# A change to a kernel

A Trainium2 kernel in raw Bass for eight cores. Each change is traced through the code before it is run; then its result is given, and at the end why.

## The inputs

From the reference program:

~~~python
kernel_name = 'mk_sandwich_d1_jaxref_r8_811da1'
~~~

The reference program's inputs, by name, type and shape, before any split over the cores:

~~~text
L0_attn_x: float32 [4, 1024, 128]
L0_attn_w_attn: float32 [384, 128]
L0_attn_b_attn: float32 [384]
L0_attn_w_proj: float32 [128, 128]
L0_attn_b_proj: float32 [128]
L0_attn_w_assign: float32 [64, 128]
L0_ffn_ln1_g: float32 [128]
L0_ffn_ln1_b: float32 [128]
L0_ffn_w_qkv: float32 [128, 384]
L0_ffn_b_qkv: float32 [384]
L0_ffn_w_o: float32 [128, 128]
L0_ffn_b_o: float32 [128]
L0_ffn_ln2_g: float32 [128]
L0_ffn_ln2_b: float32 [128]
L0_ffn_gate_w: float32 [128, 8]
L0_ffn_gate_b: float32 [8]
L0_ffn_W1: float32 [8, 128, 512]
L0_ffn_b1: float32 [8, 512]
L0_ffn_W2: float32 [8, 512, 128]
L0_ffn_b2: float32 [8, 128]
~~~

## The kernel

This version passes the check below. Parts that the changes do not touch are left out, as marked.

~~~python
import struct
from typing import Callable
from dataclasses import dataclass
import concourse.bass as bass
from concourse import mybir
from contextlib import ExitStack
P = 128
B, T, C = 4, 1024, 128
CORES = 8
OWN = B * T // CORES
H, D = 16, 8
HG, J = 4, 4
# ... lines 13 to 20 left out
PARTS = 3
PAIRS = [(1, 3), (1, 2), (1, 1), (2, 1), (3, 1), (2, 2)]
ROWS = len(PAIRS) * D
KROWS = ROWS + PARTS
MASKS = 64
# ... lines 26 to 28 left out
TABS = 8 + GS + 2 * KSPAN + NCL + NOCT
# ... lines 30 to 44 left out
class Chain:
    def __init__(self, eng, sem):
        self.eng, self.sem, self.n = eng, sem, 0
    def __call__(self, ins):
        self.n += 1
        ins.then_inc(self.sem, 1)
        self.eng.wait_ge(self.sem, self.n)
class Buffers:
    pass
def program(nc, A, out):
    ctx = ExitStack()
    v = Buffers()
    with ctx:
        def sb(name, shape, dt=fp32):
            return ctx.enter_context(nc.sbuf_tensor(name, shape, dt))
        v.sem = lambda name: ctx.enter_context(nc.semaphore(name))
        dram = lambda name, shape: nc.dram_tensor(name, shape, bf16, kind="Internal").ap()
        v.q1_dram, v.k1_dram = (dram(f"{n}_parts1", [2, PARTS, D, H, 512]) for n in "qk")
        v.c1_dram = dram("c_parts1", [PARTS, D, H, NCL])
        v.q2_dram, v.k2_dram = (dram(f"{n}_parts2", [H * D, len(PAIRS), w]) for n, w in (("q", OWN), ("k", T)))
        v.ps = ctx.enter_context(nc.psum_tensor("ps", [P, 8, 512], fp32))
        v.ident, v.identb = sb("ident", [P, P]), sb("identb", [P, P], bf16)
# ... lines 67 to 69 left out
        v.hT = sb("hT", [P, T])
        v.Qst = sb("Qst", [P, 2, HG, J, 512], bf16)
        v.Kst = sb("Kst", [P, HG, J, TK], bf16)
        v.K2 = v.Qst[:, 0, :, :, :].rearrange("p g j n -> p g (j n)").rearrange("p g (j n) -> p g j n", j=2)
        v.Q2 = sb("Q2", [P, HG, 2 * OWN], bf16)
        v.Vst = sb("Vst", [P, NT, H, HW])
        v.Vcl = sb("Vcl", [P, H // 2, 2 * HW])
        work = sb("work", [P, 2 * (T + TK) + PARTS * (T + TK) // 2])
# ... lines 78 to 81 left out
        v.QF, v.QR, v.KF, v.KR = (carve(w) for w in (T, T, TK, TK))
        v.Qp = carve(PARTS * T // 2).bitcast(bf16).rearrange("p (a n) -> p a n", a=PARTS)
        v.Kp = carve(PARTS * TK // 2).bitcast(bf16).rearrange("p (a n) -> p a n", a=PARTS)
        place[0] = 0
        v.ring = [carve(512) for _ in range(8)]
        v.Osb = [carve(512) for _ in range(2)]
        v.rec = carve(4 * J)
        v.hid = v.ring
        v.w1, v.w2 = sb("w1", [P, 3 * C]), sb("w2", [P, 3 * C])
        v.wp, v.wo = sb("wp", [P, C]), sb("wo", [P, C])
        v.bprow, v.borow = sb("bprow", [P, C]), sb("borow", [P, C])
        v.W1, v.W2 = sb("W1", [P, E, DFF]), sb("W2", [P, E, FC, C])
        v.b1T = sb("b1T", [P, E, FC])
        v.b2b = sb("b2b", [P, E, C])
        v.gw, v.gbrow, v.iota = sb("gw", [P, E]), sb("gbrow", [P, E]), sb("iota", [P, E])
        tabs = sb("tabs", [P, TABS])
        place[0] = 0
        def table(n):
            place[0] += n
            return tabs[:, place[0] - n:place[0]]
        v.tabs = tabs
        v.cols, v.qtab, v.ktab, v.ctab, v.ind = (table(n) for n in (8, GS, 2 * KSPAN, NCL, NOCT))
        (v.BQ1, v.BK1, v.BQ2, v.BK2, v.G1, v.B1, v.G2, v.B2) = range(8)
        v.bvrow = sb("bvrow", [P, 2, C])
        v.eps = sb("eps", [P, 1])
        v.stat, v.mv = sb("stat", [P, NT, 6]), sb("mv", [P, NT, 2])
# ... lines 108 to 113 stand in the diff
        v.Mpart = [sb(f"Mpart{i}", [P, PARTS * J * 4], bf16) for i in range(2)]
        v.MT = [sb(f"MT{i}", [PARTS * J * 4, P], bf16) for i in range(2)]
        v.was = sb("was", [P, NT, C])
        v.Y = v.was
        v.GL, v.red = sb("GL", [P, 6, NOWN, E]), sb("red", [P, 7, NOWN])
        v.EW = sb("EW", [P, NOWN, E])
        v.late = v.sem("late_loaded")
        v.experts_in = v.sem("experts_loaded")
        v.mask_loaded, v.maxima_set = v.sem("masks_loaded"), v.sem("maxima_rows_loaded")
        v.masked0, v.masked = v.sem("first_masks_copied"), v.sem("masks_copied")
        v.q_stored, v.k_stored = ([v.sem(f"{n}_parts_half{h}_stored") for h in range(2)] for n in "qk")
        v.c_stored, v.c_loaded = v.sem("cluster_parts_stored"), v.sem("cluster_parts_loaded")
# ... lines 126 to 132 stand in the diff
            @block.sync
            def _(sp):
                for stage in stages:
                    stage.sync(sp)
            @block.scalar
            def _(act):
# ... lines 139 to 141 left out
            def _(pool):
# ... lines 143 to 145 left out
            def _(dve):
# ... lines 147 to 149 left out
            def _(pe):
# ... lines 151 to 161 left out
def row_stats(dve, chain, v, src, n):
    for t in range(n):
        last = dve.bn_stats(v.stat[:, t, :], src(t))
    chain(last)
    for t in range(n):
        last = dve.bn_aggr(v.mv[:, t, :], v.stat[:, t, :])
# ... lines 168 to 179 stand in the diff
    cols = lambda n: slice(n * 512, n * 512 + 512)
    KC = v.KF[:, T:TK]
    ready = v.parts_ready
    grouped = lambda ap: ap.rearrange("p (g s) -> p g s", s=GS)
    flat = lambda ap: ap.rearrange("p g j n -> p (g j) n")
    def sync(sp):
        rows = A["x"].rearrange("(t p) c -> p t c", p=P)
        for n in range(2):
            sp.dma_start(v.X[:, n * 4:n * 4 + 4, :], rows[:, n * 4:n * 4 + 4, :]).then_inc(S[f"x{n}"], 16)
        sp.dma_start(v.ident[:, :], A["c_ident"]).then_inc(S["ident"], 16)
        sp.dma_start(v.w1[:, :], A["w_qkv1"]).then_inc(S["w1"], 16)
        sp.dma_start(v.was[:, :, :], A["w_assign"].rearrange("(t p) c -> p t c", p=P)).then_inc(S["was"], 16)
        sp.dma_start(v.tabs[:, :], A["c_tabs"]).then_inc(S["tabs"], 16)
        sp.dma_start(v.Qst[0:MASKS, 0, 0, 0, :], qm[:, cols(0)]).then_inc(v.mask_loaded, 16)
        sp.dma_start(v.Kst[0:MASKS, 0, 0, :], km).then_inc(v.mask_loaded, 16)
        sp.dma_start(v.Qst[0:MASKS, 1, 0, 0, :], qm[:, cols(1)]).then_inc(v.mask_loaded, 16)
        sp.dma_start(v.Qst[MAX0:MAX1].rearrange("p h g j n -> p (h g j n)"), A["c_zeros"].bitcast(bf16))          .then_inc(v.maxima_set, 16)
        sp.dma_start(v.Kst[MAX0:MAX1].rearrange("p g j n -> p (g j n)"), A["c_ones"].bitcast(bf16)).then_inc(v.maxima_set, 16)
        sp.dma_start(v.bvrow[:, 0, :], A["b_v1"].partition_broadcast(P)).then_inc(S["bv"], 16)
        store(sp, 0)
    def store(eng, n):
        for a in range(PARTS):
            eng.wait_ge(ready["q", a], n + 1)
            eng.dma_start(v.q1_dram[n, a].rearrange("d h n -> h d n"), v.Qp[:, a, cols(n)]).then_inc(v.q_stored[n], 16)
            eng.wait_ge(ready["k", a], n + 1)
            eng.dma_start(v.k1_dram[n, a].rearrange("d h n -> h d n"), v.Kp[:, a, cols(n)]).then_inc(v.k_stored[n], 16)
    def copy_query_masks(act, g):
        first = 0 if g else 1
        act.activation(v.Qst[0:MASKS, 0, g, first:J], over(v.Qst[0:MASKS, 0, 0, 0, :], J - first), ACT.Copy)
    def copy_key_masks(act, g):
        first = 0 if g else 1
        act.activation(v.Kst[0:MASKS, g, first:J].bitcast(fp32), over(v.Kst[0:MASKS, 0, 0, :].bitcast(fp32), J - first),
                       ACT.Copy).then_inc(v.masked0, 1)
    def scalar(act):
        for n in range(2):
            act.wait_ge(S["aggr"], n + 1)
            act.activation(v.small[:, 0, n * 4:n * 4 + 4], v.mv[:, n * 4:n * 4 + 4, 1], ACT.Sqrt,
                           bias=v.eps[:, 0:1]).then_inc(S["root"], 1)
            if n:
                act.activation(v.small[:, 7, 0:1], v.eps[:, 0:1], ACT.Exp)
            act.wait_ge(S["turned"], n + 1)
            act.activation(v.hT[:, cols(n)], v.ps[:, n, :], ACT.Copy).then_inc(S["hT"], 1)
        act.wait_ge(v.mask_loaded, 48)
        copy_query_masks(act, 0)
        for n in range(2):
            act.wait_ge(S["qf"], n + 1)
            act.activation(v.Qp[:, 0, cols(n)], v.QF[:, cols(n)], ACT.Copy).then_inc(ready["q", 0], 1)
            act.wait_ge(S["kf"], n + 1)
            act.activation(v.Kp[:, 0, cols(n)], v.KF[:, cols(n)], ACT.Copy).then_inc(ready["k", 0], 1)
            if n == 0:
                act.wait_ge(S["shifted"], 1)
                act.activation(v.wT[:, :], v.sm[:, :], ACT.Exp).then_inc(S["ex"], 1)
                copy_key_masks(act, 0)
            else:
                act.wait_ge(S["cx_ps"], 1)
                act.activation(v.cxT[:, :].rearrange("p (a c) -> p a c", a=2), over(v.ps[:, 1, 0:NCL], 2), ACT.Copy)\
                   .then_inc(S["cx"], 1)
            act.wait_ge(S["qr"], n + 1)
            act.activation(v.Qp[:, 1, cols(n)], v.QR[:, cols(n)], ACT.Copy).then_inc(ready["q", 1], 1)
            act.wait_ge(S["kr"], n + 1)
            act.activation(v.Kp[:, 1, cols(n)], v.KR[:, cols(n)], ACT.Copy).then_inc(ready["k", 1], 1)
        for a in range(PARTS):
            act.wait_ge(v.kc_ready, a + 1)
            act.dma_start(v.c1_dram[a].rearrange("d h n -> h d n"), v.Kp[:, a, T:TK]).then_inc(v.c_stored, 16)
# ... lines 244 to 249 stand in the diff
        chain(pool.memset(v.Vcl[:, :, :], 0.0))
        chain(pool.memset(v.Vst[:, :, :, D:D + 1], 1.0))
        chain(pool.memset(v.Vcl[0:64, :, D:D + 1], 1.0))
# ... lines 253 to 272 stand in the diff
            dve.wait_ge(S[f"x{n}"], 16)
            for t in half:
                last = dve.bn_stats(v.stat[:, t, :], v.X[:, t, :])
            chain(last)
            for t in half:
                last = dve.bn_aggr(v.mv[:, t, :], v.stat[:, t, :])
            last.then_inc(S["aggr"], 1)
            dve.wait_ge(S["root"], n + 1)
            chain(dve.reciprocal(v.small[:, 1, n * 4:n * 4 + 4], v.small[:, 0, n * 4:n * 4 + 4]))
            for t in half:
                dve.tensor_scalar(v.XN[:, t, :], v.X[:, t, :], v.mv[:, t, 0:1], v.small[:, 1, t:t + 1],
                                  ALU.subtract, ALU.mult).then_inc(S["norm"], 1)
        dve.wait_ge(S["was"], 16)
        dve.wait_ge(S["norm"], NT)
        chain(dve.tensor_tensor(v.was[:, :, :], v.was[:, :, :], v.XN[:, :, :], ALU.mult))
        dve.tensor_reduce(v.lg[:, :], v.was[:, :, :], AX.X, ALU.add).then_inc(S["lg"], 1)
        def value_q(n):
            dve.wait_ge(S["q_ps"], n + 1)
            dve.scalar_tensor_tensor(grouped(v.QF[:, cols(n)]), grouped(v.ps[:, 2 + n, :]), v.cols[:, v.BQ1:v.BQ1 + 1],
                                     over(v.qtab, NG // 2), ALU.add, ALU.mult).then_inc(S["qf"], 1)
        def value_k(n):
            dve.wait_ge(S["k_ps"], n + 1)
            dve.scalar_tensor_tensor(grouped(v.KF[:, cols(n)]), grouped(v.ps[:, 4 + n, :]), v.cols[:, v.BK1:v.BK1 + 1],
                                     sliding(v.ktab, n * KSPAN, NG // 2, NCPG, GS), ALU.add, ALU.mult).then_inc(S["kf"], 1)
        def rest_q(n):
            dve.wait_ge(ready["q", 0], n + 1)
            dve.wait_ge(S["qf"], n + 1)
            dve.tensor_tensor(v.QR[:, cols(n)], v.QF[:, cols(n)], v.Qp[:, 0, cols(n)], ALU.subtract).then_inc(S["qr"], 1)
        def rest_k(n):
            dve.wait_ge(ready["k", 0], n + 1)
            dve.wait_ge(S["kf"], n + 1)
            dve.tensor_tensor(v.KR[:, cols(n)], v.KF[:, cols(n)], v.Kp[:, 0, cols(n)], ALU.subtract).then_inc(S["kr"], 1)
        def last_q(n):
            dve.wait_ge(ready["q", 1], n + 1)
            dve.wait_ge(S["qr"], n + 1)
            dve.tensor_tensor(v.Qp[:, 2, cols(n)], v.QR[:, cols(n)], v.Qp[:, 1, cols(n)], ALU.subtract)\
               .then_inc(ready["q", 2], 1)
        def last_k(n):
            dve.wait_ge(ready["k", 1], n + 1)
            dve.wait_ge(S["kr"], n + 1)
            dve.tensor_tensor(v.Kp[:, 2, cols(n)], v.KR[:, cols(n)], v.Kp[:, 1, cols(n)], ALU.subtract)\
               .then_inc(ready["k", 2], 1)
        dve.wait_ge(S["tabs"], 16)
# ... lines 316 to 321 left out
        dve.tensor_tensor(sm, lgT, over(v.sm2[:, 0, :], NTPC, 2), ALU.subtract).then_inc(S["shifted"], 1)
# ... lines 323 to 339 left out
        chain(dve.scalar_tensor_tensor(KC, v.ps[:, 4, 0:NCL], v.cols[:, v.BK1:v.BK1 + 1], v.ctab, ALU.add, ALU.mult))
        kc = lambda part: v.Kp[:, part, T:TK]
        dve.tensor_copy(kc(0), KC).then_inc(v.kc_ready, 1)
        dve.wait_ge(v.kc_ready, 1)
        chain(dve.tensor_tensor(v.KR[:, T:TK], KC, kc(0), ALU.subtract))
        dve.tensor_copy(kc(1), v.KR[:, T:TK]).then_inc(v.kc_ready, 1)
        dve.wait_ge(v.kc_ready, 2)
        dve.tensor_tensor(kc(2), v.KR[:, T:TK], kc(1), ALU.subtract).then_inc(v.kc_ready, 1)
        last_q(1)
        last_k(1)
        dve.wait_ge(S["ident"], 16)
        dve.tensor_copy(v.identb[:, :], v.ident[:, :])
        dve.wait_ge(S["bv"], 16)
        dve.wait_ge(S["v_ps"], 1)
        dve.wait_ge(S["const"], 5)
        dve.tensor_tensor(v.Vst[:, :, :, 0:D], bank(v, 6).rearrange("p (t h d) -> p t h d", t=NT, h=H),
                          over(v.bvrow[:, 0, :].rearrange("p (h d) -> p h d", h=H), NT), ALU.add)
        for i in range(2):
            rows = slice(64 * i, 64 * i + 64)
            pairs = lambda ap: ap.rearrange("p (k i d) -> p k i d", i=2, d=D)[:, :, i, :]
            last = dve.tensor_tensor(v.Vcl[rows, :, HW * i:HW * i + D], pairs(v.ps[rows, 4, P:2 * P]),
# ... lines 361 to 366 stand in the diff
                pe.wait_ge(S["norm"], t + 1)
                last = pe.transpose(v.ps[:, n, t % 4 * C:t % 4 * C + C], v.XN[:, t, :], v.ident[:, :])
            last.then_inc(S["turned"], 1)
            if n:
                pe.wait_ge(S["lg"], 1)
                pe.transpose(v.ps[0:NT, 0, 0:P], v.lg[:, :], v.ident[:, :]).then_inc(S["lgT"], 1)
            pe.wait_ge(S["w1"], 16)
            pe.wait_ge(S["hT"], n + 1)
            pe.matmul(v.ps[:, 2 + n, :], v.w1[:, 0:C], v.hT[:, cols(n)], start=True, stop=True).then_inc(S["q_ps"], 1)
            pe.matmul(v.ps[:, 4 + n, :], v.w1[:, C:2 * C], v.hT[:, cols(n)], start=True, stop=True).then_inc(S["k_ps"], 1)
        for t in range(NT):
            last = pe.matmul(v.ps[:, 6 + t // 4, t % 4 * C:t % 4 * C + C], v.hT[:, t * P:t * P + P],
                             v.w1[:, 2 * C:3 * C], start=True, stop=True)
        last.then_inc(S["v_ps"], 1)
        pe.wait_ge(S["wT"], 1)
        pe.transpose(v.ps[:, 0, 2 * P:2 * P + NT], v.sm[:, :], v.ident[0:NT, 0:NT]).then_inc(S["wback"], 1)
        pe.wait_ge(S["aw"], 1)
        for t in range(NT):
            at = t * NOCT
            last = pe.matmul(v.ps[:, 1, at:at + NOCT], v.XN[:, t, :], v.Aw[:, at:at + NOCT], start=True, stop=True)
        last.then_inc(S["cx_ps"], 1)
        pe.wait_ge(S["kf"], 1)
# ... lines 389 to 394 stand in the diff
def stacked_rows(row, n):
    return slice(MASKS + row * D, MASKS + (row + n) * D)
def load_queries(eng, v, h, gs, sem):
    for row, a, n in Q_STACK:
        src = v.q1_dram[h, a:a + n, :, gs.start * J:gs.stop * J, :].rearrange("a d j n -> (a d) (j n)")
        eng.dma_start(v.Qst[stacked_rows(row, n), h, gs].rearrange("p g j n -> p (g j n)"), src).then_inc(sem, 16)
def load_keys(eng, v, h, gs, sem):
    for row, a, n in K_STACK:
        src = v.k1_dram[h, a:a + n, :, gs.start * J:gs.stop * J, :].rearrange("a d j n -> (a d) j n")
        eng.dma_start(v.Kst[stacked_rows(row, n), gs, :, h * 512:h * 512 + 512].rearrange("p g j n -> p (g j) n"),
                      src).then_inc(sem, 16)
def load_clusters(eng, v):
    for row, a, n in K_STACK:
        eng.dma_start(v.Kst[stacked_rows(row, n), :, :, T:TK].rearrange("p g j n -> p (g j) n"),
                      v.c1_dram[a:a + n].rearrange("a d h n -> (a d) h n")).then_inc(v.c_loaded, 16)
def store_part(eng, dram, side, a, src):
    at = [i for i, pair in enumerate(PAIRS) if pair[side] == a + 1]
    step = at[1] - at[0] if len(at) > 1 else 1
# ... lines 413 to 424 stand in the diff
            (v.bprow[:, :], A["b_proj"].partition_broadcast(P)), (v.borow[:, :], A["b_o"].partition_broadcast(P)),
            (v.gw[:, :], A["gate_w"]),
            (v.gbrow[:, :], A["gate_b"].partition_broadcast(P)), (v.iota[:, :], A["c_iota"]),
            (v.b1T[:, :, :], A["b1T"]), (v.b2b[:, :, :].rearrange("p e c -> p (e c)"), A["b2"].partition_broadcast(P))]
def expert_loads(A, v):
    return [(v.W1[:, :, :], A["W1"].rearrange("e p f -> p e f")),
            (v.W2[:, :, :, :].rearrange("p e f c -> p (e f) c"), A["W2"].rearrange("e (f p) c -> p (e f) c", p=P))]
def attend1(A, v):
    S = {n: v.sem(f"a1_{n}") for n in (
        "s1_full", "s1_free", "chain", "split", "turn", "mt", "rows0", "rows1", "s2_full", "exp", "av", "osb",
        "over", "normed")}
    UNITS = 2 * HG
    QU = T // 2
    TILES = QU // P
    M = J * TILES
# ... lines 440 to 448 left out
    place = lambda u: (u % HG, u // HG)
    def order():
        steps, waiting, due = [], [], []
        pieces = 0
        def look_ahead(want, c=0):
            nonlocal pieces
            while pieces < min(want, UNITS * PIECES):
# ... lines 456 to 461 left out
                if pieces == UNITS * PIECES:
                    due.append((c + LAST_TURN_AFTER, "turn", UNITS - 1, 0))
# ... lines 464 to 471 left out
        for c in range(UNITS * CHUNKS):
# ... lines 473 to 480 left out
                    steps.append(event[1:])
        values(len(waiting))
        steps.extend(event[1:] for event in sorted(due))
        return steps
    STEPS = order()
# ... lines 486 to 491 stand in the diff
        sp.wait_ge(v.k_stored[0], 16 * PARTS)
        load_keys(sp, v, 0, slice(0, 1), v.k_loaded[0])
        load_queries(sp, v, 0, slice(1, HG), v.q_loaded[1])
        sp.wait_ge(v.c_stored, 16 * PARTS)
        load_clusters(sp, v)
        load_keys(sp, v, 0, slice(1, HG), v.k_loaded[1])
        for u in range(UNITS):
            g, h = place(u)
# ... lines 500 to 511 stand in the diff
        for s in range(SLOTS):
            sp.wait_ge(S[f"rows{s}"], 16 * (UNITS // SLOTS))
    def spare_bank(pe, turned, overs):
        for sem, n in (("mt", turned), ("normed", overs)):
            if n:
                pe.wait_ge(S[sem], n)
    def tensor(pe):
        n1 = n2 = turned = overs = 0
        for kind, u, k in STEPS:
            g, h = place(u)
            Q, K = v.Qst[0:MAX1, h, g], v.Kst[0:MAX1, g]
            if kind == "piece":
                if k == 0:
                    pe.wait_ge(v.q_loaded[2 if h else min(g, 1)], 16 * len(Q_STACK))
# ... lines 526 to 535 stand in the diff
                q0, k0 = k * P, h * 512 + k * P
                for j in range(J):
                    at = j % 2 * (P + NCL)
                    pe.matmul(banks[:, j // 2, at:at + P], Q[:, j, q0:q0 + P], K[:, j, k0:k0 + P],
                              start=True, stop=True)
                    last = pe.matmul(banks[:, j // 2, at + P:at + P + NCL], Q[:, j, q0:q0 + P],
                                     K[:, j, T:TK], start=True, stop=True)
                last.then_inc(S["s1_full"], 1)
                n1 += 1
            elif kind == "turn":
                pe.wait_ge(S["split"], u + 1)
                spare_bank(pe, turned, overs)
                pe.transpose(v.ps[0:PARTS * M, 7, 0:P // 2].bitcast(bf16), v.Mpart[u % SLOTS][:, 0:PARTS * M],
                             v.identb[:, :])\
                  .then_inc(S["turn"], 1)
                turned += 1
            elif kind == "chunk":
                if k == 0:
                    pe.wait_ge(S[f"rows{u % SLOTS}"], 16 * (u // SLOTS + 1))
# ... lines 555 to 557 left out
                if k < 2:
                    for i in range(2):
                        last = pe.matmul(o[64 * i:64 * i + 64, :], K[:, 2 * k + i, T:TK],
                                         Q[:, 2 * k + i, :], start=True, stop=True)
                else:
                    q0, k0 = (k - 2) * P, h * 512 + (k - 2) * P
                    for j in range(J):
                        last = pe.matmul(o[:, j * P:j * P + P], K[:, j, k0:k0 + P], Q[:, j, q0:q0 + P],
# ... lines 566 to 591 left out
    def vector(dve):
        chain = Chain(dve, S["chain"])
        n1 = 0
        for kind, u, k in STEPS:
            s = u % SLOTS
            if kind == "piece":
# ... lines 598 to 605 left out
                if k == PIECES - 1:
# ... lines 607 to 612 left out
                    dve.tensor_tensor(part[2], r, part[1], ALU.subtract).then_inc(S["split"], 1)
            elif kind == "turn":
                if u >= SLOTS:
                    dve.wait_ge(S[f"rows{s}"], 16 * (u // SLOTS))
                dve.wait_ge(S["turn"], u + 1)
                dve.tensor_copy(v.MT[s][0:PARTS * M, :], v.ps[0:PARTS * M, 7, 0:P // 2].bitcast(bf16))\
                   .then_inc(S["mt"], 1)
            elif kind == "over":
                g, h = place(u)
                dve.wait_ge(S["over"], u + 1)
                heads = v.ps[:, 7, 0:QU].rearrange("p (t j r) -> p t j r", t=TILES, j=J)
                chain(dve.reciprocal(v.rec[:, 0:M], v.ps[:, 7, 0:QU].rearrange("p (n r) -> p n r", r=HW)[:, :, D]))
                att = v.XN[:, h * TILES:h * TILES + TILES, g * J * D:(g + 1) * J * D]
                dve.tensor_tensor(att.rearrange("p t (j d) -> p t j d", j=J), heads[:, :, :, 0:D],
                                  over(v.rec[:, 0:M].rearrange("p (t j) -> p t j", j=J), D, 3), ALU.mult)\
                   .then_inc(S["normed"], 1)
    def scalar(act):
        n = 0
        for kind, u, k in STEPS:
# ... lines 632 to 638 left out
            elif kind == "copy":
# ... lines 640 to 642 left out
                act.activation(v.Osb[u % 2][:, 0:QU], v.ps[:, 6, 0:QU], ACT.Copy).then_inc(S["osb"], 1)
    return Stage(sync, scalar, nothing, vector, tensor)
def attend2(A, v):
    S = {n: v.sem(f"a2_{n}") for n in (
        "slot_full", "slot_free", "chain", "chain_pool", "joined", "split", "rows0", "rows1", "s2_full", "exp", "av", "osb")}
    cuts = [(128, 128, 128, 128)] + [(256, 256)] * (HG - 2) + [(256, 128, 128)]
    spans = [(g, sum(cuts[g][:i]), cuts[g][i]) for g in range(HG) for i in range(len(cuts[g]))]
# ... lines 650 to 657 stand in the diff
    TURN_AFTER, OVER_AFTER = 3, 1
    LAG, GROUP = 2, 2
    RING, BANKS = len(v.ring), 3
    SLOTS = 2
    def order():
        steps, waiting, due = [], [], []
        pieces = [(u, k) for u in range(UNITS) for k in range(pieces_of(u))]
        fills = [(u, k) for u in range(UNITS) for k in range(steps_of(u))]
        done = 0
        start = [sum(steps_of(w) for w in range(u)) for u in range(UNITS)]
        want = [max(sum(pieces_of(w) for w in range(u + 1)) for u in range(UNITS) if max(0, start[u] - LEAD) <= c)
# ... lines 669 to 684 left out
        for c, (u, k) in enumerate(fills):
# ... lines 686 to 690 left out
            steps.append(("fill", u, k))
# ... lines 692 to 706 left out
        steps.extend(("over", w, 0) for at, w in overs)
        return steps
    STEPS = order()
    slots = [(kind, u) for kind, u, k in STEPS if kind in ("piece", "turn", "over")]
    turned, normed = ([slots.index((kind, u)) + 1 for u in range(UNITS)] for kind in ("turn", "over"))
# ... lines 712 to 737 stand in the diff
                sp.dma_start(*heavy[u - 1]).then_inc(v.experts_in, 16)
        for s in range(SLOTS):
            sp.wait_ge(S[f"rows{s}"], sent[s])
    slot = lambda n: v.ps[:, n % 2 * 2:n % 2 * 2 + 2, :]
    rows_in = lambda u: 32 * (u // SLOTS + 1)
    def tensor(pe):
# ... lines 744 to 748 left out
        for kind, u, k in STEPS:
            g, q0, nq = spans[u]
            Q, K = stack(u), v.K2[:, g]
            if kind == "piece":
                if k == 0:
                    pe.wait_ge(v.stacked2[g], loads_of(g))
                banks = free_slot()
                t, jp, half = k // 4, k // 2 % 2, k % 2
                for i in range(2):
                    rows = slice(64 * i, 64 * i + KROWS)
                    last = pe.matmul(banks[:, i, :], Q[rows, jp, t * P:t * P + P],
                                     K[rows, jp, half * 512:half * 512 + 512], start=True, stop=True)
                last.then_inc(S["slot_full"], 1)
                n1 += 1
            elif kind == "turn":
                R = PARTS * 4 * tiles(u)
                pe.wait_ge(S["split"], u + 1)
# ... lines 766 to 769 left out
            elif kind == "fill":
                if k == 0:
                    pe.wait_ge(S[f"rows{u % SLOTS}"], rows_in(u))
# ... lines 773 to 775 left out
                for a in range(keys(u)):
                    for i in range(2):
                        rows = slice(64 * i, 64 * i + KROWS)
# ... lines 779 to 802 left out
    def vector(dve):
        chain = Chain(dve, S["chain"])
        n1 = 0
        for kind, u, k in STEPS:
            s = u % SLOTS
            g, q0, nq = spans[u]
# ... lines 809 to 812 left out
            if kind == "piece":
                t, jp, half = k // 4, k // 2 % 2, k % 2
# ... lines 815 to 819 left out
                if k == pieces_of(u) - 1:
                    M = 4 * tiles(u)
                    dve.wait_ge(S["slot_free"], n1)
                    if u >= SLOTS:
                        dve.wait_ge(S["split"], u - SLOTS + 1)
                    dve.tensor_tensor(v.Mneg[s][:, 0:M], v.Mhalf[s][:, 0, 0:M], v.Mhalf[s][:, 1, 0:M], ALU.min)\
                       .then_inc(S["joined"], 1)
            elif kind == "turn":
                R = PARTS * 4 * tiles(u)
                if u >= SLOTS:
                    dve.wait_ge(S[f"rows{s}"], rows_in(u - SLOTS))
# ... lines 831 to 845 left out
    def gpsimd(pool):
        chain = Chain(pool, S["chain_pool"])
        for u in range(UNITS):
            s, M = u % SLOTS, 4 * tiles(u)
            m, r = (x[s][:, 0:M].rearrange("p (i n) -> p i n", i=2) for x in (v.Mneg, v.Mres))
            by_part = v.Mpart[s][:, 0:PARTS * M].rearrange("p (i a n) -> p i a n", i=2, a=PARTS)
            part = [by_part[:, :, a, :] for a in range(PARTS)]
            pool.wait_ge(S["joined"], u + 1)
            if u >= SLOTS:
                pool.wait_ge(S["slot_free"], turned[u - SLOTS])
            chain(pool.tensor_copy(part[0], m))
            chain(pool.tensor_tensor(r, m, part[0], ALU.subtract))
            chain(pool.tensor_copy(part[1], r))
            pool.tensor_tensor(part[2], r, part[1], ALU.subtract).then_inc(S["split"], 1)
    def scalar(act):
        n = groups = 0
        for kind, u, k in STEPS:
            if kind == "fill":
# ... lines 864 to 872 left out
            elif kind == "copy":
                nq = spans[u][2]
# ... lines 875 to 877 left out
                act.activation(v.Osb[u % 2][:, 0:nq], v.ps[:, 7, 0:nq], ACT.Copy).then_inc(S["osb"], 1)
    return Stage(sync, scalar, gpsimd, vector, tensor)
def project(pe, v, t, w):
    return pe.matmul(v.ps[:, t, 0:C], v.hT[:, t * P:t * P + P], w[:, :], start=True, stop=True)
def prepare2(v):
    S = {n: v.sem(f"p2_{n}") for n in (
# ... lines 884 to 894 stand in the diff
        for n in range(2):
            for t in range(n * 4, n * 4 + 4):
                last = pe.transpose(v.ps[:, 6 + n, t % 4 * C:t % 4 * C + C], v.XN[:, t, :], v.ident[:, :])
            last.then_inc(S["att_turned"], 1)
        for t in range(NT):
# ... lines 900 to 902 left out
            project(pe, v, t, v.wp).then_inc(S["y_ps"], 1)
        for n in range(2):
            for t in range(n * 4, n * 4 + 4):
                pe.wait_ge(S["norm_s" if n else "norm"], t % 4 + 1)
                last = pe.transpose(v.ps[:, 2 + n, t % 4 * C:t % 4 * C + C], v.XN[:, t, :], v.ident[:, :])
# ... lines 908 to 922 stand in the diff
        for n, src in ((1, v.mv[:, :, 1]), (2, v.mv[:, :, 1]), (3, vz)):
            act.wait_ge(S["aggr"], n)
            act.activation(std, src, ACT.Sqrt, bias=v.eps[:, 0:1]).then_inc(S["root"], 1)
        act.wait_ge(S["aggr"], 4)
        for t in range(4, NT):
            act.activation(v.XN[:, t, :], v.X[:, t, :], ACT.Identity, bias=shift[:, t:t + 1], scale=rr[:, t:t + 1])\
               .then_inc(S["norm_s"], 1)
        act.wait_ge(S["turned"], 1)
        act.activation(v.hT[:, 0:512], v.ps[:, 2, :], ACT.Identity, bias=col(v.B1), scale=col(v.G1))\
# ... lines 932 to 950 stand in the diff
    def vector(dve):
        chain = Chain(dve, S["chain"])
        dve.wait_ge(S["att_turned"], 2)
        dve.tensor_copy(v.hT[:, 512:T], v.ps[:, 7, :]).then_inc(S["att1"], 1)
        for t in range(NT):
# ... lines 956 to 958 left out
            dve.tensor_tensor(v.Y[:, t, :], v.ps[:, t, 0:C], v.bprow[:, :], ALU.add).then_inc(S["y"], 1)
# ... lines 960 to 966 left out
        last.then_inc(S["aggr"], 1)
        dve.wait_ge(S["root"], 1)
        chain(dve.reciprocal(rstd, std))
        dve.tensor_tensor(v.shift1[:, :], v.mv[:, :, 0], rstd, ALU.mult)
        for t in range(NT):
            last = dve.scalar_tensor_tensor(v.X[:, t, :], v.Y[:, t, :], rstd[:, t:t + 1], v.X[:, t, :],
                                            ALU.mult, ALU.add)
        chain(last)
        row_stats(dve, chain, v, lambda t: v.X[:, t, :], NT).then_inc(S["aggr"], 1)
        dve.wait_ge(S["root"], 2)
        chain(dve.reciprocal(rz, std))
        chain(dve.tensor_tensor(vz, v.mv[:, :, 1], rz, ALU.mult))
        dve.tensor_tensor(vz, vz, rz, ALU.mult).then_inc(S["aggr"], 1)
        dve.wait_ge(S["root"], 3)
        chain(dve.reciprocal(r2, std))
        chain(dve.tensor_tensor(rr, rz, r2, ALU.mult))
        dve.scalar_tensor_tensor(shift, v.mv[:, :, 0], -1.0, rr, ALU.mult, ALU.mult).then_inc(S["aggr"], 1)
        for t in range(4):
            dve.tensor_scalar(v.XN[:, t, :], v.X[:, t, :], v.mv[:, t, 0:1], rr[:, t:t + 1],
                              ALU.subtract, ALU.mult).then_inc(S["norm"], 1)
        for t in range(NOWN):
            dve.tensor_scalar(v.Z[:, t, :], v.X[:, t, :], v.mv[:, t, 0:1], rz[:, t:t + 1], ALU.subtract, ALU.mult)\
               .then_inc(S["z"], 1)
        dve.wait_ge(S["turned"], 2)
        dve.tensor_scalar(v.hT[:, 512:T], v.ps[:, 3, :], col(v.G1), col(v.B1), ALU.mult, ALU.add)\
# ... lines 992 to 1012 stand in the diff
        "att_turned", "att", "y_ps", "chain", "aggr", "root", "norm", "turned", "hT", "added")}
    std, rstd = v.small[:, 0, 0:NOWN], v.small[:, 1, 0:NOWN]
    col = lambda k: v.cols[:, k:k + 1]
    v.routed = S["hT"]
    def tensor(pe):
        pe.wait_ge(v.attended2, v.n_attended2)
        for t in range(NOWN):
            last = pe.transpose(v.ps[:, 4, t * C:t * C + C], v.XN[:, t, :], v.ident[:, :])
# ... lines 1021 to 1024 left out
        for t in range(NOWN):
            pe.wait_ge(S["norm"], t + 1)
            last = pe.transpose(v.ps[:, 5, t * C:t * C + C], v.XN[:, t, :], v.ident[:, :])
        last.then_inc(S["turned"], 1)
    def scalar(act):
        act.wait_ge(S["att_turned"], 1)
        act.activation(v.hT[:, 0:OWN], v.ps[:, 4, :], ACT.Copy).then_inc(S["att"], 1)
        act.wait_ge(S["aggr"], 1)
        act.activation(std, v.mv[:, 0:NOWN, 1], ACT.Sqrt, bias=v.eps[:, 0:1]).then_inc(S["root"], 1)
        act.wait_ge(S["turned"], 1)
        act.activation(v.hT[:, 0:OWN], v.ps[:, 5, :], ACT.Identity, bias=col(v.B2), scale=col(v.G2))\
           .then_inc(S["hT"], 1)
    def vector(dve):
        chain = Chain(dve, S["chain"])
        for t in range(NOWN):
            dve.wait_ge(S["y_ps"], t + 1)
            dve.tensor_tensor(v.Z[:, t, :], v.Z[:, t, :], v.ps[:, t, 0:C], ALU.add).then_inc(S["added"], 1)
# ... lines 1042 to 1048 left out
        last.then_inc(S["aggr"], 1)
        dve.wait_ge(S["root"], 1)
        chain(dve.reciprocal(rstd, std))
        for t in range(NOWN):
            dve.tensor_scalar(v.XN[:, t, :], v.Z[:, t, :], v.mv[:, t, 0:1], rstd[:, t:t + 1],
                              ALU.subtract, ALU.mult).then_inc(S["norm"], 1)
    return Stage(nothing, scalar, nothing, vector, tensor)
def experts(v, out):
    S = {n: v.sem(f"e_{n}") for n in (
# ... lines 1058 to 1093 left out
    def scalar(act):
# ... lines 1095 to 1104 left out
        for t in range(NOWN):
            act.wait_ge(S["aggr"], t + 1)
            act.activation(std[:, t:t + 1], v.mv[:, t, 1:2], ACT.Sqrt, bias=v.eps[:, 0:1]).then_inc(S["root"], 1)
    def vector(dve):
        chain = Chain(dve, S["chain"])
        def finish(t):
            dve.wait_ge(S["root"], t + 1)
# ... lines 1112 to 1114 left out
            dve.scalar_tensor_tensor(v.Z[:, t, :], v.X[:, t, :], v.shift1[:, t:t + 1], v.Z[:, t, :],
                                     ALU.subtract, ALU.add).then_inc(S["fin"], 1)
# ... lines 1117 to 1129 left out
        dve.tensor_tensor(delta, m2, m1, ALU.subtract).then_inc(S["delta"], 1)
# ... lines 1131 to 1146 left out
        for e in range(E):
            if e + 1 < E:
                add_b2(e + 1)
            for t in range(NOWN):
# ... lines 1151 to 1156 left out
                if e == E - 1:
# ... lines 1158 to 1160 left out
                    dve.bn_aggr(v.mv[:, t, :], v.stat[:, t, :]).then_inc(S["aggr"], 1)
# ... lines 1162 to 1167 left out
    def sync(sp):
        for t in range(NOWN):
            sp.wait_ge(S["fin"], t + 1)
            sp.dma_start(out[t * P:t * P + P, :], v.Z[:, t, :]).then_inc(S["stored"], 16)
        sp.wait_ge(S["stored"], 16 * NOWN)
# ... lines 1173 to 1203 left out
def kernel(**inputs):
# ... lines 1205 to 1220 left out
    for core in range(CORES):
        b, half = core // 2, core % 2
# ... lines 1223 to 1229 left out
    A = {n[3:]: nc.dram_tensor(n, x.shape, mybir.dt.from_np(x.dtype), kind="ExternalInput").ap()
# ... lines 1231 to 1235 left out
~~~

## The check

Each version is built for the chip and then run in the instruction-level simulator with its race detector on. The run must end, and the outputs must be finite and agree with the reference within bounds. A version can fail by a data race, a semaphore race, a deadlock, NaN or inf, wrong values, a read of memory that it has not written, or a refusal by the build. The simulator fills memory that was never written with NaN and refuses most reads of bytes that still belong to an earlier tile.

## Change 1, to the kernel above

~~~diff
--- before.py
+++ after.py
@@ -108,6 +108,7 @@
         v.small, v.shift1 = sb("small", [P, 8, NT]), sb("shift1", [P, NT])
         v.lg, v.wt = sb("lg", [P, NT]), sb("wt", [P, NT])
         v.sm, v.wT, v.sm2 = sb("sm", [NT, P]), sb("wT", [NT, P]), sb("sm2", [NT, 2, E])
+        v.fill = sb("fill", [P, 512], bf16)
         v.Aw, v.cxT = sb("Aw", [P, NCL]), sb("cxT", [P, P])
         v.Mneg, v.Mres = ([sb(f"{n}{i}", [P, J * 4]) for i in range(2)] for n in ("Mneg", "Mres"))
         v.Mhalf = [sb(f"Mhalf{i}", [P, 2, J * 4]) for i in range(2)]
@@ -126,7 +127,7 @@
         v.q_loaded, v.k_loaded = ([v.sem(f"{n}_stacked{i}_loaded") for i in range(3)] for n in "qk")
         v.parts_ready = {(n, a): v.sem(f"{n}_part{a}_ready") for n in "qk" for a in range(PARTS)}
         v.kc_ready = v.sem("cluster_parts_ready")
-        v.stored2 = v.sem("parts2_stored")
+        v.stored_q2, v.stored_k2 = v.sem("query_parts2_stored"), v.sem("key_parts2_stored")
         v.stacked2 = [v.sem(f"stack2_{g}_loaded") for g in range(HG)]
         stages = [prepare1(A, v), attend1(A, v), prepare2(v), attend2(A, v), route(v), experts(v, out)]
         with nc.Block() as block:
@@ -168,12 +169,15 @@
     return last
 def bank(v, i, n=2):
     return v.ps[:, i:i + n, :].rearrange("p a n -> p (a n)")
+def keep_busy(pe, v, i, n):
+    for _ in range(n):
+        pe.matmul(v.ps[:, i, :], v.fill[:, 0:P], v.fill[:, :], start=True, stop=True)
 def sliding(ap, at, n, step, width):
     a = ap[:, at:at + width]
     return bass.AP(a.tensor, a.offset, [a.ap[0], [step, n], [1, width]])
 def prepare1(A, v):
     S = {n: v.sem(f"p1_{n}") for n in (
-        "x0", "x1", "ident", "w1", "was", "tabs", "bv", "const", "chain", "aggr", "root", "norm", "turned", "hT",
+        "fill", "x0", "x1", "ident", "w1", "was", "tabs", "bv", "const", "chain", "aggr", "root", "norm", "turned", "hT",
         "q_ps", "k_ps", "v_ps", "lg", "lgT", "shifted", "ex", "wT", "wback", "aw", "cx_ps", "cx", "ck",
         "qf", "kf", "qr", "kr", "kc", "values")}
     qm, km = A["c_qrows"].bitcast(bf16), A["c_krows"].bitcast(bf16)
@@ -244,6 +248,13 @@
         copy_query_masks(act, 1)
         copy_key_masks(act, 1)
         store(act, 1)
+        for g in (2, 3):
+            copy_query_masks(act, g)
+            copy_key_masks(act, g)
+        act.wait_ge(v.q_stored[1], 16 * PARTS)
+        load_queries(act, v, 1, slice(0, HG), v.q_loaded[2])
+        act.wait_ge(v.k_stored[1], 16 * PARTS)
+        load_keys(act, v, 1, slice(0, HG), v.k_loaded[2])
     def gpsimd(pool):
         chain = Chain(pool, S["const"])
         chain(pool.memset(v.Vst[:, :, :, D:HW], 0.0))
@@ -253,20 +264,17 @@
         chain(pool.memset(v.Vcl[64:P, :, HW + D:HW + D + 1], 1.0))
         pool.wait_ge(S["values"], 1)
         pool.wait_ge(v.mask_loaded, 48)
-        for g in (2, 3):
-            for j in range(J):
-                pool.tensor_copy(v.Qst[0:MASKS, 0, g, j], v.Qst[0:MASKS, 0, 0, 0, :])
-                last = pool.tensor_copy(v.Kst[0:MASKS, g, j].bitcast(fp32), v.Kst[0:MASKS, 0, 0, :].bitcast(fp32))
-            last.then_inc(v.masked, 1)
+        pool.wait_ge(v.first_maxima, 2)
         for g in range(HG):
             for j in range(0 if g else 1, J):
                 last = pool.tensor_copy(v.Qst[0:MASKS, 1, g, j], v.Qst[0:MASKS, 1, 0, 0, :])
             last.then_inc(v.masked, 1)
-        pool.wait_ge(v.masked, 2 + HG)
+        pool.wait_ge(v.masked, HG)
         for rows in (slice(HW, 2 * HW), slice(3 * HW, P)):
             chain(pool.memset(v.Q2[rows].bitcast(fp32), 0.0))
     def vector(dve):
         chain = Chain(dve, S["chain"])
+        dve.memset(v.fill[:, :], 1.0).then_inc(S["fill"], 1)
         dve.memset(v.eps[:, :], EPS)
         for n in range(2):
             half = range(n * 4, n * 4 + 4)
@@ -361,6 +369,8 @@
                                      pairs(v.bvrow[rows, 0, :]), ALU.add)
         last.then_inc(S["values"], 1)
     def tensor(pe):
+        pe.wait_ge(S["fill"], 1)
+        keep_busy(pe, v, 7, 14)
         pe.wait_ge(S["ident"], 16)
         for n in range(2):
             for t in range(n * 4, n * 4 + 4):
@@ -389,6 +399,8 @@
         pe.wait_ge(S["cx"], 1)
         pe.matmul(v.ps[:, 4, 0:NCL], v.w1[:, C:2 * C], v.cxT[:, 0:NCL], start=True, stop=True)
         pe.matmul(v.ps[:, 4, P:2 * P], v.cxT[:, :], v.w1[:, 2 * C:3 * C], start=True, stop=True).then_inc(S["ck"], 1)
+        pe.wait_ge(S["qf"], 2)
+        keep_busy(pe, v, 3, 36)
     return Stage(sync, scalar, gpsimd, vector, tensor)
 Q_STACK = ((0, 0, 1), (1, 0, 1), (2, 0, 2), (4, 1, 2))
 K_STACK = ((0, 0, 3), (3, 0, 2), (5, 0, 1))
@@ -413,12 +425,14 @@
     return eng.dma_start(dram[:, at[0]:at[-1] + 1:step, :], over(src, len(at)))
 def head_rows(dram, g):
     return dram[g * J * D:(g + 1) * J * D].rearrange("(j d) i n -> (d i) j n", j=J)
-def store_all(sp, qd, kd, v, S, stored, nq, nk):
+def store_all(sp, v, S):
     for a in range(PARTS):
         sp.wait_ge(S[f"q{a + 1}"], 1)
-        store_part(sp, qd, 0, a, v.Qp[:, a, 0:nq]).then_inc(stored, 16)
-        sp.wait_ge(S[f"k{a + 1}"], 1)
-        store_part(sp, kd, 1, a, v.Kp[:, a, 0:nk]).then_inc(stored, 16)
+        store_part(sp, v.q2_dram, 0, a, v.Qp[:, a, 0:OWN]).then_inc(v.stored_q2, 16)
+        for n in range(2):
+            sp.wait_ge(S[f"k{a + 1}"], n + 1)
+            store_part(sp, v.k2_dram[:, :, n * 512:n * 512 + 512], 1, a, v.Kp[:, a, n * 512:n * 512 + 512])\
+                .then_inc(v.stored_k2, 16)
 def late_loads(A, v):
     return [(v.bvrow[:, 1, :], A["b_v2"].partition_broadcast(P)), (v.w2[:, :], A["w_qkv2"]),
             (v.wp[:, :], A["w_proj"]), (v.wo[:, :], A["w_o"]),
@@ -486,6 +500,7 @@
     late = late_loads(A, v)
     v.n_late = 16 * len(late)
     v.attended1, v.n_attended1 = S["normed"], UNITS
+    v.first_maxima = S["split"]
     def sync(sp):
         sp.wait_ge(v.q_stored[0], 16 * PARTS)
         load_queries(sp, v, 0, slice(0, 1), v.q_loaded[0])
@@ -500,12 +515,6 @@
             sp.wait_ge(S["mt"], u + 1)
             sp.dma_start(v.Qst[MAX0:MAX1, h, g].rearrange("p j (t q) -> p (j t) q", q=P),
                          v.MT[u % SLOTS][0:PARTS * M, :]).then_inc(S[f"rows{u % SLOTS}"], 16)
-            if u == 0:
-                sp.wait_ge(v.q_stored[1], 16 * PARTS)
-                load_queries(sp, v, 1, slice(0, HG), v.q_loaded[2])
-            if u == 1:
-                sp.wait_ge(v.k_stored[1], 16 * PARTS)
-                load_keys(sp, v, 1, slice(0, HG), v.k_loaded[2])
             if u == 3:
                 for dst, src in late:
                     sp.dma_start(dst, src).then_inc(v.late, 16)
@@ -526,10 +535,10 @@
                     pe.wait_ge(v.k_loaded[2 if h else min(g, 1)], 16 * len(K_STACK))
                     pe.wait_ge(v.c_loaded, 16 * len(K_STACK))
                     pe.wait_ge(v.maxima_set, 32)
-                    if u < 2:
+                    if h == 0:
                         pe.wait_ge(v.masked0, u + 1)
                     else:
-                        pe.wait_ge(v.masked, u - 1)
+                        pe.wait_ge(v.masked, g + 1)
                 if n1 >= 2:
                     pe.wait_ge(S["s1_free"], n1 - 1)
                 banks = v.ps[:, n1 % 2 * 2:n1 % 2 * 2 + 2, :]
@@ -650,8 +659,13 @@
     UNITS = len(spans)
     tiles = lambda u: spans[u][2] // P
     keys = lambda u: 512 // spans[u][2]
-    stack = lambda u: v.Q2[:, spans[u][0]][:, 2 * spans[u][1]:2 * spans[u][1] + 2 * spans[u][2]].rearrange("p (j n) -> p j n", j=2)
-    loads_of = lambda g: 16 * 2 * (1 + sum(span[0] == g for span in spans))
+    by_head = lambda g: max(cuts[g]) == P
+    def stack(u):
+        g, q0, nq = spans[u]
+        if by_head(g):
+            return v.Q2[:, g].rearrange("p (j n) -> p j n", j=2)[:, :, q0:q0 + nq]
+        return v.Q2[:, g, 2 * q0:2 * q0 + 2 * nq].rearrange("p (j n) -> p j n", j=2)
+    loads_of = lambda g: 16 * 2 * (1 + (1 if by_head(g) else len(cuts[g])))
     steps_of = lambda u: NT // keys(u) * 2
     pieces_of = lambda u: tiles(u) * 2 * 2
     LEAD, TURN_LEAD = 6, 3
@@ -712,26 +726,36 @@
     heavy = expert_loads(A, v)
     v.attended2, v.n_attended2 = S["slot_free"], len(slots)
     def sync(sp):
-        def load(g):
-            for i in range(2):
-                rows = slice(64 * i, 64 * i + ROWS)
-                for u in range(UNITS):
-                    if spans[u][0] == g:
-                        q0, nq = spans[u][1:]
-                        sp.dma_start(stack(u)[rows, :, :], head_rows(v.q2_dram, g)[:, i::2, q0:q0 + nq])\
-                          .then_inc(v.stacked2[g], 16)
+        halves = [(i, slice(64 * i, 64 * i + ROWS)) for i in range(2)]
+        def queries(g):
+            for i, rows in halves:
+                src = head_rows(v.q2_dram, g)[:, i::2, :]
+                if by_head(g):
+                    sp.dma_start(v.Q2[rows, g].rearrange("p (j n) -> p j n", j=2), src).then_inc(v.stacked2[g], 16)
+                else:
+                    for u in range(UNITS):
+                        if spans[u][0] == g:
+                            q0, nq = spans[u][1:]
+                            sp.dma_start(stack(u)[rows, :, :], src[:, :, q0:q0 + nq]).then_inc(v.stacked2[g], 16)
+        def keys_of(g):
+            for i, rows in halves:
                 sp.dma_start(v.K2[:, g][rows, :, :], head_rows(v.k2_dram, g)[:, i::2, :]).then_inc(v.stacked2[g], 16)
-        sp.wait_ge(v.stored2, 16 * 2 * PARTS)
+        sp.wait_ge(v.stored_q2, 16 * PARTS)
+        queries(0)
+        sp.wait_ge(v.stored_k2, 16 * 2 * PARTS)
         sp.wait_ge(v.ones_rows, v.n_ones_rows)
-        for g in range(HG):
-            load(g)
+        keys_of(0)
+        for g in range(1, HG):
+            queries(g)
+            keys_of(g)
         sent = [0, 0]
         for u in range(UNITS):
             g, q0, nq = spans[u]
             R = PARTS * 2 * tiles(u)
             sp.wait_ge(S["slot_free"], turned[u])
             for i in range(2):
-                sp.dma_start(stack(u)[64 * i + ROWS:64 * i + KROWS, :, :].rearrange("p j (t q) -> p (j t) q", q=P),
+                into = stack(u)[64 * i + ROWS:64 * i + KROWS, :, :]
+                sp.dma_start(into if nq == P else into.rearrange("p j (t q) -> p (j t) q", q=P),
                              v.MT[u % SLOTS][i * R:i * R + R, :]).then_inc(S[f"rows{u % SLOTS}"], 16)
             sent[u % SLOTS] += 32
             if u in (1, 2):
@@ -884,11 +908,11 @@
         "att_turned", "att0", "att1", "y_ps", "y", "z", "chain", "aggr", "root", "norm", "norm_s", "turned", "hT", "hTv",
         "q_ps", "k_ps", "v_ps", "qf", "kf", "q1", "k1",
         "qr", "kr", "q2", "k2", "q3", "k3", "const")}
-    qd, kd = v.q2_dram, v.k2_dram
     v.ones_rows, v.n_ones_rows = S["const"], 2
     Q, QR, K, KR = v.QF[:, 0:OWN], v.QR[:, 0:OWN], v.KF[:, 0:T], v.KR[:, 0:T]
     std, rstd, rz, vz, r2, rr, shift = (v.small[:, k, :] for k in range(7))
     col = lambda k: v.cols[:, k:k + 1]
+    half = lambda n: slice(n * 512, n * 512 + 512)
     def tensor(pe):
         pe.wait_ge(v.late, v.n_late)
         pe.wait_ge(v.attended1, v.n_attended1)
@@ -908,15 +932,17 @@
             last.then_inc(S["turned"], 1)
         pe.wait_ge(S["hT"], 1)
         pe.matmul(v.ps[:, 0, :], v.w2[:, 0:C], v.hT[:, 0:OWN], start=True, stop=True).then_inc(S["q_ps"], 1)
-        pe.wait_ge(S["hTv"], 1)
         for n in range(2):
-            last = pe.matmul(v.ps[:, 4 + n, :], v.w2[:, C:2 * C], v.hT[:, n * 512:n * 512 + 512],
-                             start=True, stop=True)
-        last.then_inc(S["k_ps"], 1)
+            if n:
+                pe.wait_ge(S["hTv"], 1)
+            pe.matmul(v.ps[:, 4 + n, :], v.w2[:, C:2 * C], v.hT[:, n * 512:n * 512 + 512],
+                      start=True, stop=True).then_inc(S["k_ps"], 1)
         for t in range(NT):
             last = pe.matmul(v.ps[:, 6 + t // 4, t % 4 * C:t % 4 * C + C], v.hT[:, t * P:t * P + P],
                              v.w2[:, 2 * C:3 * C], start=True, stop=True)
         last.then_inc(S["v_ps"], 1)
+        pe.wait_ge(S["y"], 2)
+        keep_busy(pe, v, 1, 40)
     def scalar(act):
         act.wait_ge(S["att_turned"], 1)
         act.activation(v.hT[:, 0:512], v.ps[:, 6, :], ACT.Copy).then_inc(S["att0"], 1)
@@ -932,19 +958,18 @@
            .then_inc(S["hT"], 1)
         act.wait_ge(S["qf"], 1)
         act.activation(v.Qp[:, 0, 0:OWN], Q, ACT.Copy).then_inc(S["q1"], 1)
-        act.wait_ge(S["kf"], 1)
-        act.activation(v.Kp[:, 0, 0:T], K, ACT.Copy).then_inc(S["k1"], 1)
         act.wait_ge(S["qr"], 1)
         act.activation(v.Qp[:, 1, 0:OWN], QR, ACT.Copy).then_inc(S["q2"], 1)
-        act.wait_ge(S["kr"], 1)
-        act.activation(v.Kp[:, 1, 0:T], KR, ACT.Copy).then_inc(S["k2"], 1)
+        for a, of, src in ((0, "kf", K), (1, "kr", KR)):
+            for n in range(2):
+                act.wait_ge(S[of], n + 1)
+                act.activation(v.Kp[:, a, half(n)], src[:, half(n)], ACT.Copy).then_inc(S[f"k{a + 1}"], 1)
     def gpsimd(pool):
         chain = Chain(pool, S["const"])
         pool.wait_ge(v.attended1, v.n_attended1)
         for rows in (slice(HW, 2 * HW), slice(3 * HW, P)):
             chain(pool.memset(v.Qst[rows, 0].bitcast(fp32), TWO_ONES))
-        pool.wait_ge(S["q2"], 1)
-        pool.tensor_tensor(v.Qp[:, 2, 0:OWN], QR, v.Qp[:, 1, 0:OWN], ALU.subtract).then_inc(S["q3"], 1)
+        pool.wait_ge(S["k3"], 2)
         pool.wait_ge(S["z"], NOWN)
         pool.wait_ge(v.late, v.n_late)
         pool.tensor_tensor(v.Z[:, :, :], v.Z[:, :, :], over(v.borow[:, :], NOWN), ALU.add)
@@ -992,21 +1017,31 @@
            .then_inc(S["hTv"], 1)
         dve.wait_ge(S["q_ps"], 1)
         dve.tensor_scalar(Q, v.ps[:, 0, :], col(v.BQ2), None, ALU.add).then_inc(S["qf"], 1)
-        dve.wait_ge(S["k_ps"], 1)
-        dve.tensor_scalar(K, bank(v, 4), col(v.BK2), None, ALU.add).then_inc(S["kf"], 1)
+        def key_value(n):
+            dve.wait_ge(S["k_ps"], n + 1)
+            dve.tensor_scalar(K[:, half(n)], v.ps[:, 4 + n, :], col(v.BK2), None, ALU.add).then_inc(S["kf"], 1)
+        key_value(0)
         dve.wait_ge(S["q1"], 1)
         dve.wait_ge(S["qf"], 1)
         dve.tensor_tensor(QR, Q, v.Qp[:, 0, 0:OWN], ALU.subtract).then_inc(S["qr"], 1)
-        dve.wait_ge(S["k1"], 1)
-        dve.wait_ge(S["kf"], 1)
-        dve.tensor_tensor(KR, K, v.Kp[:, 0, 0:T], ALU.subtract).then_inc(S["kr"], 1)
-        dve.wait_ge(S["k2"], 1)
-        dve.tensor_tensor(v.Kp[:, 2, 0:T], KR, v.Kp[:, 1, 0:T], ALU.subtract).then_inc(S["k3"], 1)
+        key_value(1)
+        for n in range(2):
+            dve.wait_ge(S["k1"], n + 1)
+            dve.wait_ge(S["kf"], n + 1)
+            dve.tensor_tensor(KR[:, half(n)], K[:, half(n)], v.Kp[:, 0, half(n)], ALU.subtract).then_inc(S["kr"], 1)
+            if n == 0:
+                dve.wait_ge(S["q2"], 1)
+                dve.wait_ge(S["qr"], 1)
+                dve.tensor_tensor(v.Qp[:, 2, 0:OWN], QR, v.Qp[:, 1, 0:OWN], ALU.subtract).then_inc(S["q3"], 1)
+        for n in range(2):
+            dve.wait_ge(S["k2"], n + 1)
+            dve.wait_ge(S["kr"], n + 1)
+            dve.tensor_tensor(v.Kp[:, 2, half(n)], KR[:, half(n)], v.Kp[:, 1, half(n)], ALU.subtract).then_inc(S["k3"], 1)
         dve.wait_ge(S["v_ps"], 1)
         dve.tensor_tensor(v.Vst[:, :, :, 0:D], bank(v, 6).rearrange("p (t h d) -> p t h d", t=NT, h=H),
                           over(v.bvrow[:, 1, :].rearrange("p (h d) -> p h d", h=H), NT), ALU.add)
     def sync(sp):
-        store_all(sp, qd, kd, v, S, v.stored2, OWN, T)
+        store_all(sp, v, S)
     return Stage(sync, scalar, gpsimd, vector, tensor)
 def route(v):
     S = {n: v.sem(f"r_{n}") for n in (
~~~

### Trace

1. The hunks, in order.
- `v.fill` [128, 512] bf16: 1 KiB per partition.
- `stored2` splits into `stored_q2` and `stored_k2`.
- `keep_busy` writes one PSUM bank n times. The semaphore `fill` is added.
- ACT, stage 1: mask copies for g 2 and 3, then loads of half 1 of Qst and Kst.
- Pool, stage 1: keeps only the h=1 query masks, after a wait on `first_maxima`.
- DVE memsets `fill`. PE runs 14 dummies in bank 7 and 36 in bank 3.
- `store_all`: key stores by halves.
- `attend1`: `first_maxima = split`; the half-1 loads leave SP; the mask waits change.
- `attend2`: `stack`, `loads_of`, the order of the SP loads, and the MT destination view.
- `prepare2`: K work by halves, `q3` moves from Pool to DVE, and PE runs 40 dummies in bank 1.

2. Are the dummies legal and written first? `dve.memset(v.fill[:, :], 1.0).then_inc(S["fill"], 1)` precedes `pe.wait_ge(S["fill"], 1)`. Stationary [128,128] and moving [128,512], both bf16, give 512 fp32 columns, one bank, with start=True. Bank 7 is next written by the V matmuls on PE itself. The Trainium skill's TensorE page has matmuls complete in program order, so `v_ps` covers the dummies too.

3. Bank 3 dummies: its reader is `value_q(1)`, which increments `qf` to 2, and PE waits for `qf` 2. The next use is attend1 piece n1=1, a PE write; its reader waits on `s1_full`. Bank 1 dummies in prepare2: the reader is the Y add for t=1, which takes `y` to 2, and PE waits for that. Both banks are free when the dummies start.

4. Mask counts. `copy_key_masks` increments `masked0` once per g, reaching 4. Units 0..3 have h=0 and wait for u+1 = 1..4. `masked` now rises 1..4 and units 4..7 wait for g+1 = 1..4. Key masks for h=1 were already awaited by h=0 units on PE. ACT is FIFO, and each key copy follows its query copy. The counts agree.

5. Can Pool's `wait_ge(v.first_maxima, 2)` deadlock? `split` reaches 2 at the last piece of unit 1 on DVE. Those pieces need `masked0` 2, loads and `maxima_set`, none from Pool. The first PE wait on `masked` is at unit 4, after all pieces of units 0 and 1. The name is set while stages are constructed, before any engine body runs. No cycle.

6. The half-1 loads on ACT. `store(act, 1)` gives three q and three k stores, so 48 on each semaphore, and the waits are 16*3. The destinations are rows 64..111 of Qst half 1 and of Kst columns 512..1023, apart from masks (0..63), from the maxima rows and from the cluster columns. `q_loaded[2]` and `k_loaded[2]` each receive three increments of 16. ring and Osb overlay Qp; ACT has now waited for both half-1 stores before its attend1 work begins, which also protects the DMA sources.

7. prepare2 order. DVE: Q, K half 0, wait `q1`, QR, K half 1, wait `k1` 1, KR half 0, wait `q2`, Q part 3, KR half 1, then `k2` for each half. ACT: q1, q2, k1 twice, k2 twice. ACT's q2 needs `qr`, which needs `q1`; k1 needs `kf` 1, already given. PE's second key matmul waits on `hTv`, issued earlier by DVE. No loop. The same-engine reads wait on `qf`, `qr`, `kf` and `kr` at matching counts.

8. Store and load counts. `stored_q2` gets 3*16 = 48, awaited as 48. `stored_k2` gets 6*16 = 96, awaited as 16*2*3. `loads_of(0)` = 64: two query and two key DMAs. For g=1: 16*2*3 = 96, four query and two key. For g=3, max(cuts) is 256, so three units: 16*2*4 = 128, six plus two. All match.

9. Views. For g=0 the tensor is split j=2, n=512, and unit 1 takes columns 128..255 of each j. The load fills the same view. With nq=128 the old rearranged destination was [3, 2, 128]; `into` is also [3, 2, 128], with 6*128 source elements for each of 3 rows' two j slots: R = 3*2*1 = 6 rows, 768 elements on both sides. Other units keep the previous view.

10. Q2's writers. Pool in stage 1 ends with `chain(pool.memset(v.Q2[rows].bitcast(fp32), 0.0))` on `slice(HW, 2 * HW)` and `slice(3 * HW, P)`. HW follows from QU = 512 = TILES*J*HW, or 4*4*HW, so HW = 32 and the rows are 32..63 and 96..127. The query loads write rows 0..47 and 64..111, so rows 32..47 and 96..111 are written by both. The memset must land first.

11. What orders them? Formerly SP waited for `stored2` and then `v.ones_rows` 2 before `load(g)`; `ones_rows` is prepare2's Pool `const`, incremented after the stage-1 memsets. The old `q3` too came from Pool. Now the text is `sp.wait_ge(v.stored_q2, 16 * PARTS)`, `queries(0)`, and only afterwards `sp.wait_ge(v.ones_rows, v.n_ones_rows)`.

12. Does `stored_q2` carry an order from Pool? It needs q1 and q2 from ACT and q3 from DVE. These lead back through `hT`, `norm` and PE to `attended1`, which is DVE's `normed`. Attend1's latest printed Pool dependence is `pe.wait_ge(v.masked, g + 1)`, at most 4. Pool issues the Q2 memsets after `pool.wait_ge(v.masked, HG)`, so no value of `masked` covers them. The memsets raise stage 1's `const` to 6 and 7, while DVE's printed wait is for 5. Pool waits on its own chain, but nothing on the path to SP waits on Pool afterwards.

13. Could an unseen line close it? Attend1 has `nothing` for Pool, and the printed waiter of prepare2's `const` is SP, after `queries(0)`. Some PE, ACT and DVE waits are left out; no printed one supplies the edge. In time the memsets probably finish long before, so stale zeros over queries are unlikely, but the two writes lack an order. `keys_of(0)`, the later heads and the maxima rows stay behind `ones_rows`.

14. Weighing. Counts, banks, views and cycles hold. The fault is a write-write pair on Q2[32:48, 0] and Q2[96:112, 0] between Pool's memset and SP's early `queries(0)` DMAs, left without a semaphore path by moving the load ahead of `ones_rows` and taking `q3` off Pool. The forecast is that the race detector reports it; the doubt is a left-out wait or a detector that goes by time.

Verdict before the run: it fails with a data race (chance of passing: 27 in 100).

### Result

The version failed with a data race.

~~~text
RaceCondition: Single-core race (core 0)
WRITE(Q2) without proper synchronization with prior op WRITE(Q2) which is Pool instruction #25, but this WRITE is only synchronized with Pool instructions through #24. The current op is SDMA packets on HWDGE queue of SP (qSPDynamicHW) engines 0,1,2,3,4,5,6,7,8,9,10,11,12,13,14,15 (#63 on engine 0).
Prior Instruction I-928 :  PL Memset wait:S[masks_copied]>=4 out=[dt.float32@Q2_set+65536:[[2048, 32], [1, 2048]]] mode=Const constant=0  update:S[p1_const]++1
Current Instruction I-144 :  SP DMACopy wait:S[query_parts2_stored]>=48 out=[dt.bfloat16@Q2_set:[[4096, 48], [512, 2], [1, 512]]] in=[dt.bfloat16@q_parts2_set:[[512, 48], [49152, 2], [1, 512]]] queue=qSPDynamicHW mode=Copy oob_is_err=True cce_op=AluOpType.bypass single_packet=False ant_dge_precooked=True  update:S[stack2_0_loaded]+=16
~~~

## Trying a fix

Steps 10 to 14 found this: Pool #25, offset 65536 over 2048-element rows, is the memset of `Q2` rows 32..63; SP's 48-row DMA is `queries(0)`, ordered only through #24. The existing `ones_rows` wait supplies the missing edge and needs no new semaphore.

~~~diff
--- before.py
+++ after.py
@@ -742,7 +742,7 @@
                 sp.dma_start(v.K2[:, g][rows, :, :], head_rows(v.k2_dram, g)[:, i::2, :]).then_inc(v.stacked2[g], 16)
         sp.wait_ge(v.stored_q2, 16 * PARTS)
+        sp.wait_ge(v.ones_rows, v.n_ones_rows)
         queries(0)
         sp.wait_ge(v.stored_k2, 16 * 2 * PARTS)
-        sp.wait_ge(v.ones_rows, v.n_ones_rows)
         keys_of(0)
         for g in range(1, HG):
~~~

Pool's stage 1 chain waits for both `Q2` memsets before prepare2's two `const` increments, so `ones_rows` at 2 orders both halves of `queries(0)`. Those increments need only `attended1` and earlier Pool work, never an attend2 load, so no cycle appears. The loads still precede the `stored_k2` wait, and no count or space changes. The remaining risk is a second fault hidden behind this race, likely small because the other printed counts and views agree. Chance of passing: 87 in 100.

The patched version passed the check.

The patch cures the fault: `ones_rows` at 2 follows both `Q2` memsets, and `queries(0)` stays ahead of the `stored_k2` wait. The pass confirms this in the simulator; the patched version was not run on a chip. It gives up the freedom to load before prepare2's `Qst` memsets, which those loads do not need. By the code, chaining the `Q2` memsets before Pool's `masked` copies would also supply the path; that was not run.

## Why change 1 failed

The rule that decides is the message's: a write by one engine and a DMA write of the same bytes issued by another need a semaphore path or a draining barrier between them, however far apart they are in time. Before the change the path was indirect: SP waited for `v.ones_rows` before any `load(g)`, and Pool's `q3` also fed `stored2`.

On a chip, a late memset would zero loaded query rows. Nothing forbids that, but the DMA comes after attention 1 and stage 2's arithmetic, so actual harm is unlikely and was not run.

The trace in hindsight. The forecast was right, and for the real cause. Steps 10 to 12 decided it.

Step 9 is false in "6*128 source elements for each of 3 rows' two j slots": 6*128 = 768 is the whole transfer, and each of the 3*2 slots gets 128. Step 6 is false in "ring and Osb overlay Qp": `v.ring` takes the first 8*512 = 4096 floats of `work`, over `QF`, `QR`, `KF` and part of `KR`, while `Qp` starts at 2*(T + TK), which is above 4096. `Osb`, from 4096 to 5120, does reach `Qp`, and so does `v.rec` behind it. Step 6 is also false in "`q_loaded[2]` and `k_loaded[2]` each receive three increments of 16": `Q_STACK` has four entries, so `q_loaded[2]` receives four, 64 in all, and PE waits for `16 * len(Q_STACK)`, also 64. Only `k_loaded[2]` receives three.

The recounts of 48 and 96 stores, `loads_of` 64, 96 and 128, and `const` 5, 6, 7 hold. Step 13 left open whether an unseen line orders the writes; the message settles that none does for the reported pair. The patched version keeps the dummies, mask counts and moved loads of steps 2 to 9, so the check accepts them together. Step 13's guess about timing remains not run.

To carry over. When a load is moved ahead of a semaphore wait, or a producer moves to another engine, list every earlier writer or reader of the destination that the old wait or producer ordered only indirectly, such as an initial memset on Pool, and find a path for each.
